# A change to a kernel

A Trainium2 kernel in Tile for eight cores. Each change is traced through the code before it is run; then its result is given, and at the end why.

## The inputs

From the reference program:

~~~python
kernel_name = 'mk_conv_preact_d4_conv_nhwc32_b369cd'
~~~

The reference program's inputs, by name, type and shape, before any split over the cores:

~~~text
x: bfloat16 [16, 224, 224, 32]
L0_conv_gamma: bfloat16 [32]
L0_conv_beta: bfloat16 [32]
L0_conv_moving_mean: bfloat16 [32]
L0_conv_moving_var: bfloat16 [32]
L1_conv_R_real: bfloat16 [32, 32, 32, 32]
L1_conv_R_imag: bfloat16 [32, 32, 32, 32]
L1_conv_W: bfloat16 [32, 32]
L1_conv_b: bfloat16 [32]
L2_conv_W: bfloat16 [7, 7, 1, 32]
L2_conv_b: bfloat16 [32]
L3_conv_R_real: bfloat16 [32, 32, 64, 64]
L3_conv_R_imag: bfloat16 [32, 32, 64, 64]
~~~

## The kernel

This version passes the check below.

~~~python
import math
import ml_dtypes
import numpy as np
import concourse.bass as bass
from concourse import mybir
from concourse.libnrt import (
    PhysicalAddress,
    get_dma_mask_from_physical,
    logical_to_physical_core_id,
)
from concourse.kernels.custom_comms.mesh import tile_mesh_alltoall_device
BF = mybir.dt.bfloat16
F32 = mybir.dt.float32
I32 = mybir.dt.int32
AL = mybir.AluOpType
AF = mybir.ActivationFunctionType
AX = mybir.AxisListType
GROUPS = [list(range(8))]
N = 224
J = 112
SCALES = (2, 4, 8, 16)
def input_shard_spec():
    ax = ("core_a", "core_b", "hbm")
    return {
        "x": (ax, None, None, None),
        "L1_conv_R_real": (None, None, ax, None),
        "L1_conv_R_imag": (None, None, ax, None),
        "L3_conv_R_real": (None, None, ax, None),
        "L3_conv_R_imag": (None, None, ax, None),
    }
def _row(t, r):
    if r < 56:
        h = 56 * t + r
    elif r < 59:
        h = 56 * t + r
    elif r < 62:
        h = 56 * t - 3 + (r - 59)
    else:
        return None
    return h if 0 <= h < N else None
def _in_row(u, p):
    if u == 0:
        return p if p < 123 else None
    if p < 112:
        return 112 + p
    return 101 + (p - 112) if p < 123 else None
def _zero_sum(m):
    b = m.astype(ml_dtypes.bfloat16).astype(np.float64)
    ulp = 2.0 ** (np.floor(np.log2(np.maximum(np.abs(b), 1e-30))) - 7)
    for k in range(1, m.shape[1]):
        used = set()
        for _ in range(40):
            e = b[:, k].sum()
            ok = [i for i in range(len(b)) if i not in used and ulp[i, k] <= abs(e) * 1.5 and b[i, k] != 0]
            if not ok or abs(e) < 1e-6:
                break
            i = min(ok, key=lambda i: abs(abs(e) - ulp[i, k]) + abs(b[i, k] - np.sign(e) * ulp[i, k] - m[i, k]) * 0.3)
            v = b[i, k] - np.sign(e) * ulp[i, k]
            if abs(e - np.sign(e) * ulp[i, k]) >= abs(e):
                break
            b[i, k] = float(np.float32(v).astype(ml_dtypes.bfloat16))
            used.add(i)
    return b
ALPHA2 = N / 256.0
def _consts():
    c = {}
    h = np.arange(N)
    s = 1.0 / 16.0
    for name, K in (("1", 32), ("3", 64)):
        a = np.arange(K)
        ang = 2 * np.pi * ((np.outer(h, a)) % N) / N
        Fm = np.stack([np.cos(ang) * s, -np.sin(ang) * s], -1).reshape(N, 2 * K)
        Fm = _zero_sum(Fm)
        Ft = np.zeros((128, 4, 2 * K))
        for q in range(2):
            for t in range(4):
                Ft[64 * q:64 * q + 56, t] = Fm[56 * t:56 * t + 56]
        c["F" + name] = Ft.reshape(128, -1)
        k = np.arange(K)[:, None]
        D = np.cos(np.pi * (h[None] + 0.5) * k / N) * np.where(k == 0, 1.0, math.sqrt(2.0)) / 16.0
        D = _zero_sum(D.T).T
        Dj = np.zeros((128, 2, K))
        for q in range(2):
            Dj[:J, q] = D[:, q::2].T
        c["D" + name] = Dj.reshape(128, -1)
        Dm = np.zeros((128, 2, J))
        for q in range(2):
            Dm[:K, q] = D[:, q::2]
        c["M" + name] = Dm.reshape(128, -1)
        w = np.where(a == 0, 1.0, 2.0)
        Gm = np.stack([np.cos(ang) * w * s, -np.sin(ang) * w * s], -1).reshape(N, 2 * K)
        if name == "1":
            G = np.zeros((128, 4, 64))
            for t in range(4):
                for r in range(64):
                    hh = _row(t, r)
                    if hh is not None:
                        G[:2 * K, t, r] = Gm[hh]
        else:
            G = np.zeros((128, 2, 128))
            for u in range(2):
                for t2 in range(2):
                    G[:, u, 64 * t2:64 * t2 + 56] = Gm[112 * u + 56 * t2:112 * u + 56 * t2 + 56].T
        c["G" + name] = G.reshape(128, -1)
    B = np.zeros((128, 4, 4, 64))
    sel = np.zeros((128, 4, 64))
    for t in range(4):
        for p in range(128):
            hi = _in_row(t // 2, p)
            if hi is None:
                continue
            for r in range(64):
                ho = _row(t, r)
                if ho is None:
                    continue
                sel[p, t, r] = hi == ho
                for k, sc in enumerate(SCALES):
                    lo = (sc - 1) // 2
                    B[p, t, k, r] = -lo <= hi - ho <= sc - 1 - lo
    c["B"] = B.reshape(128, -1)
    c["S"] = sel.reshape(128, -1)
    IK = np.zeros((128, 2, 64))
    for k, d in enumerate((-1.5, -0.5, 0.5, 1.5)):
        IK[64 * (k % 2):64 * (k % 2) + 64, k // 2] = np.eye(64) * d / (5 * math.log(2.0))
    c["IK"] = IK.reshape(128, -1)
    c["I"] = np.eye(128)
    S3 = np.zeros((128, 2, 64))
    S3[:64, 0] = np.eye(64)
    S3[64:, 1] = np.eye(64)
    c["S3"] = S3.reshape(128, -1)
    own = np.zeros((128, 1))
    own[0:56] = 1
    own[64:120] = 1
    c["own"] = own
    A = np.zeros((128, 56, 128))
    for ho in range(56):
        for par in range(2):
            for r in range(62):
                hi = r if r < 59 else r - 62
                dh = hi - ho + 3
                if 0 <= dh < 7:
                    A[par * 7 + dh, ho, par * 64 + r] = 1
    bf = np.concatenate([c[k] for k in ("F1", "F3", "D1", "D3", "M1", "M3", "G1", "G3", "B", "S", "IK", "I", "S3", "own")], 1)
    offs, o = {}, 0
    for k in ("F1", "F3", "D1", "D3", "M1", "M3", "G1", "G3", "B", "S", "IK", "I", "S3", "own"):
        offs[k] = (o, c[k].shape[1])
        o += c[k].shape[1]
    f = {}
    p = np.arange(128)
    f["I"] = np.eye(128)
    f["one"] = np.ones((128, 128))
    ch = np.arange(32)
    f["M32"] = ((p[:, None] % 32) // 2 == ch[None] // 2) / (2.0 * N * N)
    f["M16"] = ((p[:, None] % 32) // 2 == np.arange(16)[None]) * 1.0
    f["M16c"] = (p[:, None] // 8 == np.arange(16)[None]) * 1.0
    f["m4"] = (p[:, None] % 4 == np.arange(4)[None]) * 1.0
    f["sgn"] = np.where((p // 32) % 2 == 0, 1.0, -1.0)[:, None]
    mk = np.ones((128, 2))
    for q in range(2):
        mk[64 * q + 59:64 * q + 62, 0] = 0
        mk[64 * q + 56:64 * q + 59, 1] = 0
    f["edge"] = mk
    f["own"] = own
    f["eps"] = np.full((128, 1), 1e-7)
    ff = np.concatenate([f[k] for k in f], 1).astype(np.float32)
    foffs, o = {}, 0
    for k in f:
        foffs[k] = (o, f[k].shape[1])
        o += f[k].shape[1]
    return bf.astype(ml_dtypes.bfloat16), offs, ff, foffs, A[:14].reshape(14, -1).astype(ml_dtypes.bfloat16)
def kernel(tc, ins, outs):
    nc = tc.nc
    PS = bass.MemoryType.PSUM
    out = outs[0]
    pid = nc.sync.partition_id()
    pida = nc.scalar.partition_id()
    bfc, bo, f32c, fo, a_np = _consts()
    cb_d = nc.inline_tensor(bfc, name="cbf")
    cf_d = nc.inline_tensor(f32c, name="cf32")
    a_d = nc.inline_tensor(a_np, name="cband")
    V, S, T, P = nc.vector, nc.scalar, nc.tensor, nc.gpsimd
    ENG = [0]
    def mm(o, l, r, start=True, stop=True, pos=None):
        kw = {} if pos is None else {"tile_position": pos}
        T.matmul(o, l, r, start=start, stop=stop, **kw)
    def evac(o, i, eng=None):
        ENG[0] += 1
        if eng == "v" or (eng is None and ENG[0] % 2):
            V.tensor_copy(o, i)
        else:
            S.copy(o, i)
    with tc.tile_pool(name="const", bufs=1) as cp, tc.tile_pool(name="big", bufs=4, space=PS) as pb, tc.tile_pool(name="stat", bufs=2) as st, tc.tile_pool(name="dram", bufs=1, space=bass.MemoryType.DRAM) as dp:
        cb = cp.tile([128, bfc.shape[1]], BF, name="cb")
        cf = cp.tile([128, f32c.shape[1]], F32, name="cf")
        nc.scalar.dma_start(cb[:], cb_d[:])
        nc.scalar.dma_start(cf[:], cf_d[:])
        def cbv(k):
            o, n = bo[k]
            return cb[:, o:o + n]
        def cfv(k):
            o, n = fo[k]
            return cf[:, o:o + n]
        Ib = cbv("I")
        If = cfv("I")
        one = cfv("one")
        Bm = cbv("B").rearrange("p (t k r) -> p t k r", t=4, k=4)
        Sm = cbv("S").rearrange("p (t r) -> p t r", t=4)
        eps = cfv("eps")
        def rsqrt(dst, v, n, name):
            t_ = st.tile([128, n], F32, name="rs" + name)
            yi = dst[:].bitcast(I32)
            V.tensor_scalar(yi, v[:].bitcast(I32), 1, None, AL.logical_shift_right)
            V.tensor_scalar(yi, yi, -1, 0x5F375A00, AL.mult, AL.add)
            for _ in range(3):
                V.tensor_tensor(t_[:], dst[:], dst[:], AL.mult)
                V.tensor_tensor(t_[:], t_[:], v[:], AL.mult)
                V.tensor_scalar(t_[:], t_[:], -0.5, 1.5, AL.mult, AL.add)
                V.tensor_tensor(dst[:], dst[:], t_[:], AL.mult)
        X = [None, None]
        Xv = [None, None]
        XL = 32 * 4 * J
        def alloc_X(s, pool, **kw):
            X[s] = pool.tile([128, XL + 16], BF, name=f"X{s}", **kw)
            Xv[s] = X[s][:, :XL].rearrange("p (c t j) -> p c t j", c=32, t=4)
            V.memset(X[s][:, XL:], 0.0)
        alloc_X(0, cp)
        par = cp.tile([128, 4, 32], BF, name="par")
        for i, k in enumerate(("gamma", "beta", "moving_mean", "moving_var")):
            nc.gpsimd.dma_start(par[:, i, :], ins["L0_conv_" + k][:].unsqueeze(0).broadcast_to([128, 32]))
        Gc = cp.tile([128, 32], F32, name="Gc")
        Bc = cp.tile([128, 32], F32, name="Bc")
        gv = cp.tile([128, 32], F32, name="gv")
        V.tensor_scalar(gv[:], par[:, 3, :], 1e-3, None, AL.add)
        rsqrt(Gc, gv, 32, "G")
        V.tensor_tensor(Gc[:], Gc[:], par[:, 0, :], AL.mult)
        V.tensor_tensor(Bc[:], Gc[:], par[:, 2, :], AL.mult)
        V.tensor_tensor(Bc[:], par[:, 1, :], Bc[:], AL.subtract)
        bL1 = cp.tile([32, 1], BF, name="bL1")
        nc.gpsimd.dma_start(bL1[:], ins["L1_conv_b"][:].unsqueeze(1))
        b2 = cp.tile([128, 32], BF, name="b2")
        nc.gpsimd.dma_start(b2[:], ins["L2_conv_b"][:].unsqueeze(0).broadcast_to([128, 32]))
        b2s = cp.tile([128, 32], F32, name="b2s")
        V.tensor_scalar(b2s[:], b2[:], 2.25, None, AL.mult)
        wb = cp.tile([128, 128], BF, name="wb")
        w4 = cp.tile([128, 32], BF, name="w4")
        nc.gpsimd.dma_start(w4[:], ins["L1_conv_W"][:, :].unsqueeze(1).broadcast_to([32, 4, 32]))
        V.tensor_tensor(
            wb[:].rearrange("p (c t) -> p c t", t=4),
            w4[:].unsqueeze(2).broadcast_to([128, 32, 4]),
            cfv("m4").unsqueeze(1).broadcast_to([128, 32, 4]),
            AL.mult,
        )
        w1 = cp.tile([32, 32], BF, name="w1")
        nc.gpsimd.dma_start(w1[:], ins["L1_conv_W"][:, :])
        WT = cp.tile([32, 32], BF, name="WT")
        pw1 = pb.tile([32, 32], BF, name="pw1", tag="big")
        T.transpose(pw1[:], w1[:], Ib[0:32, 0:32])
        V.tensor_copy(WT[:], pw1[:])
        BD = cp.tile([128, 128], BF, name="BD")
        pw = pb.tile([128, 128], BF, name="pw", tag="big")
        T.transpose(pw[:], wb[:], Ib)
        V.tensor_copy(BD[:], pw[:])
        def rstd(mean, ex2, n, name):
            var = st.tile([128, n], F32, name="var" + name)
            V.tensor_tensor(var[:], mean, mean, AL.mult)
            V.tensor_tensor(var[:], ex2, var[:], AL.subtract)
            V.tensor_scalar(var[:], var[:], 0.0, 1e-5, AL.max, AL.add)
            r = st.tile([128, n], F32, name="r" + name)
            rsqrt(r, var, n, name)
            return var, r
        def L0_load(s, tag, eng):
            xin = mp.tile([128, 2, N, 32], BF, name=f"xin{s}", tag=tag)
            for u in range(2):
                for qt in range(4):
                    wsl = slice(56 * qt, 56 * qt + 56)
                    eng.dma_start(xin[0:112, u, wsl, :], ins["x"][s, 112 * u:112 * u + 112, wsl, :])
                lo = (112, 101)[u]
                eng.dma_start(xin[112:123, u], ins["x"][s, lo:lo + 11])
            return xin
        def L0_stats(s, xin, pool):
            gs = pb.tile([128, 2, 512], F32, name="gp", tag="big")
            gp, sp = gs[:, 0, 0:128], gs[:, 1, 0:1]
            n = 0
            for u in range(2):
                for b in range(56):
                    blk = xin[0:112, u, 4 * b:4 * b + 4, :].rearrange("p w c -> p (w c)")
                    mm(gp, blk, blk, start=n == 0, stop=n == 111)
                    mm(sp, blk, cbv("own")[0:1, :].broadcast_to([112, 1]) if False else onesb[0:112, :], start=n == 0, stop=n == 111)
                    n += 1
            s2 = pool.tile([128, 2], F32, name="s2")
            junk = pool.tile([128, 128], F32, name="junk")
            V.scalar_tensor_tensor(junk[:], gp, 1.0, If, AL.mult, AL.mult, accum_out=s2[:, 1:2])
            V.tensor_copy(s2[:, 0:1], sp)
            tmp = pool.tile([128, 64], F32, name="tmps")
            for k in range(2):
                V.tensor_scalar(tmp[:, 32 * k:32 * k + 32], cfv("M32"), s2[:, k:k + 1], None, AL.mult)
            tot = pb.tile([128, 64], F32, name="tot", tag="big")
            mm(tot[:], one, tmp[:])
            tots = pool.tile([128, 64], F32, name="tots")
            V.tensor_copy(tots[:], tot[:])
            mean = tots[:, 0:32]
            var, r = rstd(mean, tots[:, 32:64], 32, "0")
            ext = pool.tile([128, 64], F32, name="ext")
            V.memset(ext[:], 0.0)
            xq = xin[0:112].rearrange("p u (q w) c -> p (u q) (w c)", q=4)
            tr = [pool.tile([128, 1792], BF, name="tr%d" % k) for k in range(2)]
            OPS = (AL.max, AL.min)
            for i in range(1, 8):
                for k, op in enumerate(OPS):
                    V.tensor_tensor(tr[k][0:112], xq[:, 0] if i == 1 else tr[k][0:112], xq[:, i], op)
            w = 28
            while w >= 7:
                for k, op in enumerate(OPS):
                    a = tr[k]
                    V.tensor_tensor(a[0:112, 0:32 * w], a[0:112, 0:32 * w], a[0:112, 32 * w:64 * w], op)
                w //= 2
            for k, op in enumerate(OPS):
                V.tensor_reduce(
                    ext[0:112, 32 * k:32 * k + 32], tr[k][0:112, 0:224].rearrange("p (w c) -> p c w", c=32), AX.X, op
                )
            et = pb.tile([64, 128], F32, name="et", tag="big")
            T.transpose(et[:, 0:112], ext[0:112, :], If[0:112, 0:112])
            ev = pool.tile([64, 1], F32, name="ev")
            V.tensor_reduce(ev[0:32], et[0:32, 0:112], AX.X, AL.max)
            V.tensor_reduce(ev[32:64], et[32:64, 0:112], AX.X, AL.min)
            dg = pool.tile([64, 64], F32, name="dg")
            V.tensor_scalar(dg[:], If[0:64, 0:64], ev[:], None, AL.mult)
            eb = pb.tile([128, 64], F32, name="eb", tag="big")
            mm(eb[:], one[0:64, :], dg[:])
            nx = pool.tile([128, 64], F32, name="nx")
            for k in range(2):
                V.tensor_tensor(nx[:, 32 * k:32 * k + 32], eb[:, 32 * k:32 * k + 32], mean, AL.subtract)
                V.tensor_tensor(nx[:, 32 * k:32 * k + 32], nx[:, 32 * k:32 * k + 32], r[:], AL.mult)
            mx = pool.tile([128, 1], F32, name="mx")
            mn = pool.tile([128, 1], F32, name="mn")
            V.tensor_reduce(mx[:], nx[:, 0:32], AX.X, AL.max)
            V.tensor_reduce(mn[:], nx[:, 32:64], AX.X, AL.min)
            di = pool.tile([128, 1], F32, name="di")
            V.tensor_tensor(di[:], mx[:], mn[:], AL.subtract)
            V.tensor_scalar(di[:], di[:], 1e-7, None, AL.add)
            V.reciprocal(di[:], di[:])
            mn2 = pool.tile([128, 1], F32, name="mn2")
            V.tensor_scalar(mn2[:], mn[:], 1.0 + 2e-6, None, AL.mult)
            Ac = pool.tile([128, 32], F32, name="Ac")
            V.tensor_scalar(Ac[:], r[:], di[:], None, AL.mult)
            tau = pool.tile([128, 32], F32, name="tau")
            V.reciprocal(tau[:], r[:])
            V.tensor_scalar(tau[:], tau[:], mn2[:], None, AL.mult)
            V.tensor_tensor(tau[:], tau[:], mean, AL.add)
            return tau, Ac
        def L0_main(s, xin, tau, Ac, pool, cgs):
            for cg in cgs:
                for ci in range(4):
                    c = 4 * cg + ci
                    V.tensor_scalar(
                        zr[0:123, ci, :, 8:232], xin[0:123, :, :, c], tau[0:123, c:c + 1], Ac[0:123, c:c + 1], AL.subtract, AL.mult
                    )
                z = zr[0:123].rearrange("p c u w -> p (c u) w")
                ss = [pool.tile([128, 8, 240], BF, name="s%dt" % k, bufs=2) for k in (2, 4, 8)]
                s2, s4, s8 = [x[0:123] for x in ss]
                V.tensor_tensor(s2[:, :, 0:239], z[:, :, 0:239], z[:, :, 1:240], AL.add)
                V.tensor_tensor(s4[:, :, 1:238], s2[:, :, 0:237], s2[:, :, 2:239], AL.add)
                s16 = pool.tile([128, 8, 240], BF, name="s16t", bufs=1)[0:123]
                P.tensor_tensor(s8[:, :, 3:236], s4[:, :, 1:234], s4[:, :, 5:238], AL.add)
                P.tensor_tensor(s16[:, :, 7:232], s8[:, :, 3:228], s8[:, :, 11:236], AL.add)
                sv = [x.rearrange("p (c u) w -> p c u w", u=2) for x in (s2, s4, s8, s16)]
                Ls = []
                for kp in range(2):
                    L = pool.tile([128, 2, 4, 4, J], BF, name="L", bufs=3)
                    for q in range(2):
                        for u in range(2):
                            m = pb.tile([128, 2, 512], F32, name="m", tag="big")
                            for t2 in range(2):
                                for k2 in range(2):
                                    k = 2 * kp + k2
                                    o = 8 + q
                                    mm(
                                        m[64 * k2:64 * k2 + 64, t2, 0:448],
                                        Bm[0:123, 2 * u + t2, k, :],
                                        sv[k][:, :, u, o:o + 223:2],
                                        pos=(0, 64 * k2),
                                    )
                            S.activation(
                                L[:, q, :, 2 * u:2 * u + 2, :].rearrange("p c t j -> p t c j"),
                                m[:, :, 0:448].rearrange("p t (c j) -> p t c j", c=4),
                                AF.Ln,
                                bias=eps[:, 0:1],
                            )
                    Ls.append(L)
                for ch in range(2):
                    nm = pb.tile([128, 2, 512], F32, name="nm", tag="big")
                    for b in range(2):
                        ci = 2 * ch + b
                        c = 4 * cg + ci
                        for kp in range(2):
                            for q in range(2):
                                mm(
                                    nm[64 * q:64 * q + 64, b, 0:448],
                                    DG[:, c, kp, :],
                                    Ls[kp][:, q, ci].rearrange("p t j -> p (t j)"),
                                    start=kp == 0,
                                    stop=False,
                                    pos=(0, 64 * q),
                                )
                        for t in range(4):
                            for q in range(2):
                                mm(
                                    nm[64 * q:64 * q + 64, b, t * J:(t + 1) * J],
                                    Sm[0:123, t, :],
                                    xin[0:123, t // 2, q:q + 223:2, c],
                                    start=False,
                                    stop=t == 3,
                                    pos=(0, 64 * q),
                                )
                        dst = X[s][:, 448 * c:448 * c + 448]
                        if b == 0:
                            V.tensor_scalar(dst, nm[:, b, 0:448], Bc[:, c:c + 1], None, AL.add)
                        else:
                            S.activation(dst, nm[:, b, 0:448], AF.Identity, bias=Bc[:, c:c + 1])
        onesb = cp.tile([128, 1], BF, name="onesb")
        V.memset(onesb[:], 1.0)
        with tc.tile_pool(name="main", bufs=1, reuse_waits="tile") as mp:
            W = [None]
            def sumsq(s, name):
                acc = st.tile([128, 16], F32, name="acc")
                for g in range(16):
                    xs_ = X[s][:, 896 * g:896 * g + 896]
                    if g % 2 == 0:
                        sq = mp.tile([128, 896], BF, name="sqA", tag="sqA")
                        S.activation(sq[:], xs_, AF.Square, accum_out=acc[:, g:g + 1])
                    else:
                        sq = mp.tile([128, 896], BF, name="sqV", tag="sqV")
                        V.scalar_tensor_tensor(sq[:], xs_, 1.0, xs_, AL.mult, AL.mult, accum_out=acc[:, g:g + 1])
                accm = st.tile([128, 16], F32, name="accm")
                V.tensor_scalar(accm[:], acc[:], cfv("own"), 1.0 / (2.0 * N * N), AL.mult, AL.mult)
                return accm
            def finish(accm, lhs, sums, name):
                tot = pb.tile([128, 32], F32, name="gtot", tag="big")
                mm(tot[:, 0:16], lhs, sums)
                mm(tot[:, 16:32], one, accm[:])
                tots = st.tile([128, 32], F32, name="gtots")
                V.tensor_copy(tots[:], tot[:])
                _, r = rstd(tots[:, 0:16], tots[:, 16:32], 16, "g" + name)
                return tots[:, 0:16], r
            def gstats(s, name):
                accm = sumsq(s, name)
                ps = pb.tile([128, 32], F32, name="gst", tag="big")
                own = cbv("own")
                for g in range(16):
                    for b in range(7):
                        mm(ps[:, g:g + 1], X[s][:, 896 * g + 128 * b:896 * g + 128 * b + 128], own, start=b == 0, stop=b == 6)
                sv = st.tile([128, 16], F32, name="sv")
                V.tensor_scalar(sv[:], ps[:, 0:16], 1.0 / (2.0 * N * N), None, AL.mult)
                return finish(accm, one, sv[:], name)
            def perpart(v, name, mk="M16"):
                j = st.tile([128, 16], F32, name="pj")
                o = st.tile([128, 1], F32, name=name)
                V.scalar_tensor_tensor(j[:], v, 1.0, cfv(mk), AL.mult, AL.mult, accum_out=o[:])
                return o
            def fwd(s, L, K, gl):
                accm = sumsq(s, L)
                Fm = cbv("F" + L).rearrange("p (t a) -> p t a", t=4)
                Dv = cbv("D" + L).rearrange("p (q k) -> p q k", q=2)
                Tt = mp.tile([128, 2, 2 * K, 32], BF, name="Tt", tag="T")
                nch = 512 // (2 * K)
                for cc in range(32 // nch):
                    tp = pb.tile([128, 2, 512], F32, name="tp", tag="big")
                    for ci in range(nch):
                        c = cc * nch + ci
                        for t in range(4):
                            for q in range(2):
                                base = (c * 4 + t) * J
                                mm(
                                    tp[:, q, ci * 2 * K:(ci + 1) * 2 * K],
                                    X[s][64 * q:64 * q + 56, base:base + 128],
                                    Fm[64 * q:64 * q + 56, t, :],
                                    start=t == 0,
                                    stop=t == 3,
                                    pos=(64 * q, 0),
                                )
                    for q in range(2):
                        evac(
                            Tt[0:J, q, :, cc * nch:(cc + 1) * nch].rearrange("p a c -> p c a"),
                            tp[0:J, q, :].rearrange("p (c a) -> p c a", c=nch),
                        )
                Vs = (mp if L == "1" else W[0]).tile([128, 8, gl * K], BF, name="Vs" + L, tag="Vs" + L, bufs=2)
                Vf = Vs[:].rearrange("p d f -> p (d f)")
                G = K // 2
                gpt = min(G, 1024 // K)
                for gg in range(G // gpt):
                    vp = pb.tile([128, 2, 512], F32, name="vp", tag="big")
                    vf = vp[:].rearrange("p b f -> p (b f)")
                    for gi in range(gpt):
                        g = gg * gpt + gi
                        for q in range(2):
                            mm(
                                vf[:, gi * K:gi * K + K],
                                Tt[0:J, q, 4 * g:4 * g + 4, :].rearrange("p a c -> p (a c)"),
                                Dv[0:J, q, :],
                                start=q == 0,
                                stop=q == 1,
                            )
                    if gg == 0:
                        dc = st.tile([32, 1], F32, name="dc")
                        V.tensor_copy(dc[:], vf[0:32, 0:1])
                        sums = st.tile([32, 16], F32, name="sums")
                        V.tensor_scalar(sums[:], cfv("M16")[0:32], dc[:], 128.0 / (N * N), AL.mult, AL.mult)
                        mean, r = finish(accm, one[0:32], sums[:], L)
                        rp = perpart(r[:], "rp" + L)
                        rpc = perpart(r[:], "rpc" + L, "M16c")
                        mpp = perpart(mean, "mp" + L)
                        rm = st.tile([128, 1], F32, name="rm" + L)
                        V.tensor_tensor(rm[:], rp[:], mpp[:], AL.mult)
                        V.tensor_scalar(rp[:], rp[:], ALPHA2 ** -2, None, AL.mult)
                    V.tensor_scalar(Vf[:, gg * gpt * K:(gg + 1) * gpt * K], vf[:, 0:gpt * K], rp[:], None, AL.mult)
                    if gg == 0:
                        rms = st.tile([128, 1], F32, name="rms" + L)
                        V.tensor_scalar(rms[:], rm[:], N / ALPHA2, None, AL.mult)
                        V.tensor_scalar(Vf[0:32, 0:1], vf[0:32, 0:1], rp[0:32], rms[0:32], AL.mult, AL.subtract)
                Vr = (mp if L == "1" else W[0]).tile([128, 8, gl * K], BF, name="Vr" + L, tag="Vr" + L, bufs=2)
                tile_mesh_alltoall_device(tc, Vr[:], Vs[:], replica_groups=GROUPS)
                return rpc, rm, Vr
            def mix(s, L, K, gl, Rq, Vr):
                npair = gl * K
                Yr = (mp if L == "1" else W[0]).tile([128, 8, npair], BF, name="Yr" + L, tag="Vs" + L, bufs=2)
                ppt = min(npair, 128)
                for h in range(npair // ppt):
                    yp = pb.tile([128, 2, 512], F32, name="yp", tag="big")
                    yf = yp[:].rearrange("p b f -> p (b f)")
                    for pi in range(ppt):
                        pr = h * ppt + pi
                        for k2 in range(2):
                            sl = slice(64 * k2, 64 * k2 + 64)
                            mm(yf[sl, 8 * pi:8 * pi + 8], Rq[sl, pr, :], Vr[sl, :, pr], pos=(64 * k2, 64 * k2))
                    evac(
                        Yr[:, :, h * ppt:(h + 1) * ppt],
                        yf[:, 0:8 * ppt].rearrange("p (r i) -> p i r", i=8),
                    )
                Y = (mp if L == "1" else W[0]).tile([128, 8, npair], BF, name="Y" + L, tag="Vr" + L, bufs=2)
                tile_mesh_alltoall_device(tc, Y[:], Yr[:], replica_groups=GROUPS)
                return Y
            def inv_u(s, L, K, Y):
                G = K // 2
                Yg = Y[:].rearrange("p d (g k) -> p (d g) k", k=K)
                Yt = mp.tile([128, 32, 2 * K], BF, name="Yt", tag="R1")
                gpt = 8
                for gg in range(G // gpt):
                    yp = pb.tile([128, 8, 128], BF, name="ytp", tag="big")
                    for gi in range(gpt):
                        T.transpose(yp[0:K, gi, :], Yg[:, gg * gpt + gi, :], Ib)
                    evac(
                        Yt[0:K, :, gg * gpt * 4:(gg + 1) * gpt * 4].rearrange("p i a -> p a i"),
                        yp[0:K].rearrange("p g (a i) -> p (g a) i", i=32),
                    )
                U = mp.tile([128, 32, 224], BF, name="U", tag="T")
                Mv = cbv("M" + L)
                for i4 in range(8):
                    up = pb.tile([128, 2, 512], F32, name="up", tag="big")
                    for ii in range(4):
                        i = 4 * i4 + ii
                        mm(up[0:2 * K, ii // 2, (ii % 2) * 224:(ii % 2) * 224 + 224], Yt[0:K, i, :], Mv[0:K, :], pos=(0, 0))
                    evac(
                        U[0:2 * K, 4 * i4:4 * i4 + 4, :].rearrange("p (b i) w -> p b (i w)", b=2),
                        up[0:2 * K, :, 0:448],
                    )
                return U
            def build_R(L, K, gl):
                npair = gl * K
                Rq = (mp if L == "1" else W[0]).tile([128, npair, 64], BF, name="Rq" + L, tag="R" + L)
                re, im = ins[f"L{L}_conv_R_real"], ins[f"L{L}_conv_R_imag"]
                for g in range(gl):
                    for v, order in enumerate(((re, im), (im, re))):
                        rn = W[0].tile([128, 32, K], BF, name="rn", tag="xT", bufs=2)
                        for k2 in range(2):
                            for ri in range(2):
                                p0 = 64 * k2 + 32 * ri
                                nc.sync.dma_start(
                                    rn[p0:p0 + 32], order[ri][:, :, 2 * g + k2, :].rearrange("i j b -> j i b")
                                )
                        dst = Rq[:, g * K:(g + 1) * K, 32 * v:32 * v + 32]
                        src = rn[:].rearrange("p i b -> p b i")
                        if v == 0:
                            S.activation(dst, src, AF.Copy, scale=cfv("sgn")[:, 0:1])
                        else:
                            V.tensor_copy(dst, src)
                return Rq
            def build_band():
                ws = cp.tile([14, 4, 2, 32], BF, name="ws")
                V.memset(ws[:], 0.0)
                at = mp.tile([14, 56, 128], BF, name="at", tag="T")
                nc.sync.dma_start(at[:].rearrange("p a b -> p (a b)"), a_d[:])
                for par_ in range(2):
                    for q in range(2):
                        for s4 in range(4):
                            dw = 2 * (s4 - 2 + q) + par_ - q + 3
                            if 0 <= dw < 7:
                                nc.sync.dma_start(ws[7 * par_:7 * par_ + 7, s4, q, :], ins["L2_conv_W"][:, dw, 0, :])
                band = mp.tile([128, 256, 64], BF, name="band", tag="xinB")
                P.memset(band[:, :, 56:64], 0.0)
                for h4 in range(14):
                    bp = pb.tile([128, 4, 256], F32, name="bp", tag="big")
                    for hh in range(4):
                        mm(bp[:, hh, :], at[:, 4 * h4 + hh, :], ws[:].rearrange("p s q c -> p (s q c)"))
                    evac(band[:, :, 4 * h4:4 * h4 + 4].rearrange("p m h -> p h m"), bp[:])
                return band
            def inv1(s, rp, rm, U):
                G1 = cbv("G1").rearrange("p (t r) -> p t r", t=4)
                BDs = st.tile([128, 128], BF, name="BDs")
                V.tensor_scalar(BDs[:], BD[:], rp[:], None, AL.mult)
                for jb in range(7):
                    tp = pb.tile([128, 16, 128], BF, name="xtp", tag="big")
                    for ji in range(16):
                        j = 16 * jb + ji
                        T.transpose(tp[:, ji, :], X[s][:, j:j + 127 * J + 1:J], Ib)
                    xT = W[0].tile([128, 16, 128], BF, name="xT", tag="xT", bufs=2)
                    evac(xT[:], tp[:], "s")
                    for j8 in range(2):
                        j0 = 16 * jb + 8 * j8
                        vp = pb.tile([128, 2, 512], F32, name="v1", tag="big")
                        vv = vp[:].rearrange("p b (c t j) -> p b c t j", c=32, t=4)
                        for b in range(2):
                            for ji in range(4):
                                mm(vv[:, b, :, :, ji], xT[:, 8 * j8 + 4 * b + ji, :], BDs[:], start=ji == 0, stop=False)
                        for b in range(2):
                            for t in range(4):
                                for q in range(2):
                                    j1 = q * J + j0 + 4 * b
                                    mm(
                                        vv[64 * q:64 * q + 64, b, :, t, :],
                                        G1[0:64, t, :],
                                        U[0:64, :, j1:j1 + 4],
                                        start=False,
                                        stop=t == 3,
                                        pos=(0, 64 * q),
                                    )
                        for b in range(2):
                            j1 = j0 + 4 * b
                            xv = X[s][:, :XL].rearrange("p (x j) -> p x j", j=J)[:, :, j1:j1 + 4]
                            V.scalar_tensor_tensor(
                                xv, vp[:, b].rearrange("p (x j) -> p x j", j=4), 0.0, xv, AL.max, AL.add
                            )
            def betafix(Y, rm):
                rmb = st.tile([128, 1], BF, name="rmb")
                V.tensor_copy(rmb[:], rm[:])
                pbt = pb.tile([32, 1], F32, name="pbt", tag="big")
                mm(pbt[:], WT[:], rmb[0:32, :], pos=(0, 0))
                bt = st.tile([32, 1], F32, name="bt")
                V.tensor_tensor(bt[:], bL1[:], pbt[:], AL.subtract)
                V.tensor_scalar(bt[:], bt[:], N / ALPHA2, None, AL.mult)
                V.tensor_scalar(Y[0:32, 0, 0:1], Y[0:32, 0, 0:1], bt[:], None, AL.add)
            def L2(s, band):
                mean, r = gstats(s, "2")
                sc = st.tile([128, 16], F32, name="sc2")
                V.tensor_scalar(sc[:], r[:], 2.25, None, AL.mult)
                for cg in range(4):
                    xm = W[0].tile([128, 8, 4, 116], BF, name="xm", tag="mid", bufs=2)
                    P.memset(xm[:, :, :, 0:2], 0.0)
                    P.memset(xm[:, :, :, 114:116], 0.0)
                    for c2 in range(4):
                        g = 4 * cg + c2
                        cs = slice(2 * c2, 2 * c2 + 2)
                        src = Xv[s][:, 2 * g:2 * g + 2]
                        mg = mean[:, g:g + 1]
                        V.tensor_scalar(xm[:, cs, 1:3, 2:114], src[:, :, 1:3], mg, None, AL.subtract)
                        for e, t in enumerate((0, 3)):
                            V.tensor_scalar(
                                xm[:, cs, t, 2:114], src[:, :, t], mg, cfv("edge")[:, e:e + 1], AL.subtract, AL.mult
                            )
                    for c4 in range(2):
                        y = W[0].tile([128, 4, 4 * J], BF, name="y2", tag="xT", bufs=2)
                        for cp2 in range(2):
                            cv = pb.tile([128, 2, 512], F32, name="cv", tag="big")
                            for b in range(2):
                                c8 = 4 * c4 + 2 * cp2 + b
                                c = 8 * cg + c8
                                for s4 in range(4):
                                    for q in range(2):
                                        pofs = s4 - 2 + q
                                        mm(
                                            cv[64 * q:64 * q + 64, b, 0:448],
                                            band[:, (s4 * 2 + q) * 32 + c, :],
                                            xm[:, c8, :, 2 + pofs:2 + pofs + J],
                                            start=s4 == 0,
                                            stop=s4 == 3,
                                            pos=(0, 64 * q),
                                        )
                                S.activation(
                                    y[:, 2 * cp2 + b, :],
                                    cv[:, b, 0:448],
                                    AF.Relu,
                                    bias=b2s[:, c:c + 1],
                                    scale=sc[:, c // 2:c // 2 + 1],
                                )
                        x0 = 3584 * cg + 1792 * c4
                        xv = X[s][:, x0:x0 + 1792]
                        V.tensor_tensor(xv, xv, y[:].rearrange("p c f -> p (c f)"), AL.add)
            stage = dp.tile([8, 7, 112, 1792], BF, name="stage")
            def out_piece(s, U, pc, O):
                u, w0 = pc // 4, 56 * (pc % 4)
                G3 = cbv("G3").rearrange("p (u r) -> p u r", u=2)
                S3 = cbv("S3").rearrange("p (q r) -> p q r", q=2)
                for bs in ((0, 1), (2, 3)):
                    bs = [b for b in bs if 8 * b < 28]
                    op = pb.tile([128, 2, 512], F32, name="op", tag="big")
                    blk = []
                    for bi, b in enumerate(bs):
                        nj = min(8, 28 - 8 * b)
                        ov = op[:, bi, 0:64 * nj].rearrange("p (j q c) -> p j q c", j=nj, q=2)
                        blk.append((ov, w0 // 2 + 8 * b, nj))
                    for ov, j0, nj in blk:
                        for q in range(2):
                            mm(
                                ov[:, :, q, :],
                                G3[:, u, :],
                                U[:, :, q * J + j0:q * J + j0 + nj].rearrange("p c j -> p j c"),
                                start=q == 0,
                                stop=False,
                            )
                    for ov, j0, nj in blk:
                        for q in range(2):
                            for t2 in range(2):
                                mm(
                                    ov[64 * t2:64 * t2 + 64, :, q, :],
                                    S3[:, q, :],
                                    Xv[s][:, :, 2 * u + t2, j0:j0 + nj].rearrange("p c j -> p j c"),
                                    start=False,
                                    stop=q == 1,
                                    pos=(0, 64 * t2),
                                )
                    n = sum(64 * x[2] for x in blk)
                    evac(
                        O[:, 16 * bs[0]:16 * bs[0] + n // 32, :].rearrange("p w c -> p (w c)"),
                        op[:].rearrange("p b f -> p (b f)")[:, 0:n],
                    )
            def store_own(s, pc, O):
                u, w0 = pc // 4, 56 * (pc % 4)
                for t2 in range(2):
                    r0 = 112 * u + 56 * t2
                    nc.scalar.dma_start(
                        out[s, r0:r0 + 56, w0:w0 + 56, :].rearrange("h w c -> h (w c)"),
                        O[64 * t2:64 * t2 + 56].rearrange("p w c -> p (w c)"),
                        cond=pida == 0,
                    )
            def send(cc, sem, dsts, srcs, first, sync):
                for di, src in enumerate(srcs):
                    for arm in tc.SwitchCoreId([mybir.EngineType.Pool], n=128):
                        lg = arm.logical
                        me = lg % 8
                        if me == 0:
                            if first and di == 0:
                                cc.wait_entry_barrier(synchronizes=sync)
                            continue
                        dst = logical_to_physical_core_id(lg - me, arm.node_id_4, trn_type="TRN2")
                        pa_ = PhysicalAddress.from_phys(dst)
                        mask = get_dma_mask_from_physical(int(arm) % 128, dst)
                        NENG[me] = bin(mask).count("1")
                        cc.remote_dma(
                            dsts(me - 1, di),
                            src,
                            remote_sem=sem,
                            pid=pa_.pnc,
                            routing_id=pa_.rid,
                            dma_engine_mask=mask,
                        )
            def arrive(cc, sem, acq, n=1):
                for arm in tc.SwitchCoreId([mybir.EngineType.Pool], n=128):
                    if arm.logical % 8 == 0:
                        cc.wait_inc(sem, 2 * n * sum(NENG[1:]), acquire=acq)
            def halves(O):
                return [O[64 * t2:64 * t2 + 56].rearrange("p w c -> p (w c)") for t2 in range(2)]
            def L3_out_dram(s, U):
                with tc.collective(replica_groups=GROUPS, shared_outs=[stage[:]], sems=4, stream="od") as cc:
                    for pc in range(8):
                        u, w0 = pc // 4, 56 * (pc % 4)
                        O = W[0].tile([128, 56, 32], BF, name="O", tag="xT", bufs=2)
                        out_piece(s, U, pc, O)
                        store_own(s, pc, O)
                        send(
                            cc,
                            cc.sems[pc // 2],
                            lambda k, t2: stage[pc, k, 56 * t2:56 * t2 + 56, :],
                            halves(O),
                            pc == 0,
                            [stage[:]],
                        )
                    for pp in range(4):
                        arrive(cc, cc.sems[pp], [stage[2 * pp:2 * pp + 2]], 2)
                for pc in range(8):
                    u, w0 = pc // 4, 56 * (pc % 4)
                    nc.sync.dma_start(
                        out[2 + s:16:2, 112 * u:112 * u + 112, w0:w0 + 56, :].rearrange("k h w c -> k h (w c)"),
                        stage[pc],
                        cond=pid == 0,
                    )
            def L3_out_sbuf(s, U, pool, bufs):
                for pc in range(8):
                    u, w0 = pc // 4, 56 * (pc % 4)
                    O = pool.tile([128, 56, 32], BF, name="O", tag="O", bufs=3)
                    out_piece(s, U, pc, O)
                    store_own(s, pc, O)
                    sg = bufs[pc % len(bufs)]
                    with tc.collective(replica_groups=GROUPS, shared_outs=[sg[:, :, :]], sems=1, alternate_barrier_sems=True) as cc:
                        send(
                            cc,
                            cc.sems[0],
                            lambda k, t2: sg[64 * t2:64 * t2 + 56, k, :],
                            halves(O),
                            True,
                            [sg[:, :, :]],
                        )
                        arrive(cc, cc.sems[0], [sg[:, :, :]])
                    for t2 in range(2):
                        r0 = 112 * u + 56 * t2
                        nc.sync.dma_start(
                            out[2 + s:16:2, r0:r0 + 56, w0:w0 + 56, :].rearrange("k h w c -> h k (w c)"),
                            sg[64 * t2:64 * t2 + 56, :, :],
                            cond=pid == 0,
                        )
            NENG = [0] * 8
            f1, Y1, f3, Y3 = [None] * 2, [None] * 2, [None] * 2, [None] * 2
            xs = [L0_load(0, "xinA", nc.sync), None]
            with tc.tile_pool(name="phA", bufs=1) as pa:
                W[0] = pa
                DG = pa.tile([128, 32, 2, 64], BF, name="DG")
                zr = pa.tile([128, 4, 2, 240], BF, name="zr")
                P.memset(zr[:], 0.0)
                for c in range(32):
                    S.activation(DG[:, c].rearrange("p k r -> p (k r)"), cbv("IK"), AF.Copy, scale=Gc[:, c:c + 1])
                xs[1] = L0_load(1, "xinB", nc.scalar)
                ta = L0_stats(0, xs[0], pa)
                Rq1 = build_R("1", 32, 2)
                L0_main(0, xs[0], ta[0], ta[1], pa, range(0, 4))
                tb = L0_stats(1, xs[1], pa)
                L0_main(0, xs[0], ta[0], ta[1], pa, range(4, 8))
                alloc_X(1, mp, tag="xinA")
                f1[0] = fwd(0, "1", 32, 2)
                Y1[0] = mix(0, "1", 32, 2, Rq1, f1[0][2])
                L0_main(1, xs[1], tb[0], tb[1], pa, range(8))
            with tc.tile_pool(name="phB", bufs=1, reuse_waits="tile") as pB:
                W[0] = pB
                f1[1] = fwd(1, "1", 32, 2)
                band = build_band()
                Rq3 = build_R("3", 64, 4)
                Y1[1] = mix(1, "1", 32, 2, Rq1, f1[1][2])
                def stage1(s):
                    rpc, rm, _ = f1[s]
                    betafix(Y1[s], rm)
                    inv1(s, rpc, rm, inv_u(s, "1", 32, Y1[s]))
                stage1(0)
                L2(0, band)
                f3[0] = fwd(0, "3", 64, 4)
                stage1(1)
                Y3[0] = mix(0, "3", 64, 4, Rq3, f3[0][2])
                L2(1, band)
                L3_out_dram(0, inv_u(0, "3", 64, Y3[0]))
                f3[1] = fwd(1, "3", 64, 4)
                Y3[1] = mix(1, "3", 64, 4, Rq3, f3[1][2])
                U1 = inv_u(1, "3", 64, Y3[1])
            with tc.tile_pool(name="phC", bufs=1, reuse_waits="tile") as pC:
                sgs = [pC.tile([128, 7, 1792], BF, name=f"sg{i}") for i in range(2)]
                sgs = [t_[:] for t_ in sgs]
                sgs.append(mp.tile([128, 7, 1792], BF, name="sgB", tag="xinB")[:])
                sgs.append(X[0][:, 0:12544].rearrange("p (k f) -> p k f", k=7))
                L3_out_sbuf(1, U1, pC, sgs)
~~~

## The check

Each version is built for the chip and then run in the instruction-level simulator with its race detector on. The run must end, and the outputs must be finite and agree with the reference within bounds. A version can fail by a data race, a semaphore race, a deadlock, NaN or inf, wrong values, a read of memory that it has not written, or a refusal by the build. The simulator fills memory that was never written with NaN and refuses most reads of bytes that still belong to an earlier tile. Tile gives a tile its slot at its first write; tiles of one tag take their slots in the order in which the code first writes them, while other ready work may be reordered; a deadlock over slots is found when the kernel is built. The race detector takes semaphore waits and drains, with what follows from them, as order. Queue order serves between TensorE's matmuls and transposes, except in the row-tile case below; on another engine it does not order a compute instruction's write after an earlier compute instruction's read, whatever the distance. It also counts as data races, when nothing orders them, two engines on one PSUM bank and 32-partition quadrant, reads included; two matmuls from different row tiles of one tiling mode into one bank and quadrant; and two Pool instructions in which different Q7 cores both read or both write the same 16 partitions, the cores being counted from each operand's start partition. A wait on an engine's compute instruction covers its earlier compute instructions. Most reads of SBUF or PSUM bytes last written under another tensor's name are refused, padding included.

## Change 1, to the kernel above

~~~diff
--- before.py
+++ after.py
@@ -270,14 +270,15 @@
             return var, r
         def L0_load(s, tag, eng):
             xin = mp.tile([128, 2, N, 32], BF, name=f"xin{s}", tag=tag)
+            yield xin
             for u in range(2):
                 for qt in range(4):
                     wsl = slice(56 * qt, 56 * qt + 56)
                     eng.dma_start(xin[0:112, u, wsl, :], ins["x"][s, 112 * u:112 * u + 112, wsl, :])
                 lo = (112, 101)[u]
                 eng.dma_start(xin[112:123, u], ins["x"][s, lo:lo + 11])
-            return xin
-        def L0_stats(s, xin, pool):
+            yield xin
+        def L0_stats(s, xin, pool, hold=None):
             gs = pb.tile([128, 2, 512], F32, name="gp", tag="big")
             gp, sp = gs[:, 0, 0:128], gs[:, 1, 0:1]
             n = 0
@@ -308,6 +309,10 @@
             for i in range(1, 8):
                 for k, op in enumerate(OPS):
                     V.tensor_tensor(tr[k][0:112], xq[:, 0] if i == 1 else tr[k][0:112], xq[:, i], op)
+                if hold is not None and i == 4:
+                    V.tensor_copy(
+                        hold[0:112, :, 0:N:56, 0], tr[0][0:112, 0:8].rearrange("p (u q) -> p u q", u=2)
+                    )
             w = 28
             while w >= 7:
                 for k, op in enumerate(OPS):
@@ -413,10 +418,7 @@
                                     pos=(0, 64 * q),
                                 )
                         dst = X[s][:, 448 * c:448 * c + 448]
-                        if b == 0:
-                            V.tensor_scalar(dst, nm[:, b, 0:448], Bc[:, c:c + 1], None, AL.add)
-                        else:
-                            S.activation(dst, nm[:, b, 0:448], AF.Identity, bias=Bc[:, c:c + 1])
+                        V.tensor_scalar(dst, nm[:, b, 0:448], Bc[:, c:c + 1], None, AL.add)
         onesb = cp.tile([128, 1], BF, name="onesb")
         V.memset(onesb[:], 1.0)
         with tc.tile_pool(name="main", bufs=1, reuse_waits="tile") as mp:
@@ -425,7 +427,7 @@
                 acc = st.tile([128, 16], F32, name="acc")
                 for g in range(16):
                     xs_ = X[s][:, 896 * g:896 * g + 896]
-                    if g % 2 == 0:
+                    if g % (4 if name == "1" and s == 0 else 2) == 0:
                         sq = mp.tile([128, 896], BF, name="sqA", tag="sqA")
                         S.activation(sq[:], xs_, AF.Square, accum_out=acc[:, g:g + 1])
                     else:
@@ -603,11 +605,11 @@
                         mm(bp[:, hh, :], at[:, 4 * h4 + hh, :], ws[:].rearrange("p s q c -> p (s q c)"))
                     evac(band[:, :, 4 * h4:4 * h4 + 4].rearrange("p m h -> p h m"), bp[:])
                 return band
-            def inv1(s, rp, rm, U):
+            def inv1(s, rp, U, jbs):
                 G1 = cbv("G1").rearrange("p (t r) -> p t r", t=4)
                 BDs = st.tile([128, 128], BF, name="BDs")
                 V.tensor_scalar(BDs[:], BD[:], rp[:], None, AL.mult)
-                for jb in range(7):
+                for jb in jbs:
                     tp = pb.tile([128, 16, 128], BF, name="xtp", tag="big")
                     for ji in range(16):
                         j = 16 * jb + ji
@@ -818,7 +820,7 @@
                         )
             NENG = [0] * 8
             f1, Y1, f3, Y3 = [None] * 2, [None] * 2, [None] * 2, [None] * 2
-            xs = [L0_load(0, "xinA", nc.sync), None]
+            xs = [list(L0_load(0, "xinA", nc.sync))[0], None]
             with tc.tile_pool(name="phA", bufs=1) as pa:
                 W[0] = pa
                 DG = pa.tile([128, 32, 2, 64], BF, name="DG")
@@ -826,8 +828,10 @@
                 P.memset(zr[:], 0.0)
                 for c in range(32):
                     S.activation(DG[:, c].rearrange("p k r -> p (k r)"), cbv("IK"), AF.Copy, scale=Gc[:, c:c + 1])
-                xs[1] = L0_load(1, "xinB", nc.scalar)
-                ta = L0_stats(0, xs[0], pa)
+                ld1 = L0_load(1, "xinB", nc.sync)
+                xs[1] = next(ld1)
+                ta = L0_stats(0, xs[0], pa, hold=xs[1])
+                next(ld1)
                 Rq1 = build_R("1", 32, 2)
                 L0_main(0, xs[0], ta[0], ta[1], pa, range(0, 4))
                 tb = L0_stats(1, xs[1], pa)
@@ -838,21 +842,27 @@
                 L0_main(1, xs[1], tb[0], tb[1], pa, range(8))
             with tc.tile_pool(name="phB", bufs=1, reuse_waits="tile") as pB:
                 W[0] = pB
-                f1[1] = fwd(1, "1", 32, 2)
-                band = build_band()
-                Rq3 = build_R("3", 64, 4)
-                Y1[1] = mix(1, "1", 32, 2, Rq1, f1[1][2])
-                def stage1(s):
+                def stage1(s, parts):
                     rpc, rm, _ = f1[s]
                     betafix(Y1[s], rm)
-                    inv1(s, rpc, rm, inv_u(s, "1", 32, Y1[s]))
-                stage1(0)
+                    U = inv_u(s, "1", 32, Y1[s])
+                    for part in parts:
+                        inv1(s, rpc, U, part)
+                        yield
+                for _ in stage1(0, [range(7)]):
+                    pass
+                band = build_band()
+                f1[1] = fwd(1, "1", 32, 2)
                 L2(0, band)
+                Y1[1] = mix(1, "1", 32, 2, Rq1, f1[1][2])
+                Rq3 = build_R("3", 64, 4)
                 f3[0] = fwd(0, "3", 64, 4)
-                stage1(1)
+                st1 = stage1(1, [range(0, 3), range(3, 7)])
+                next(st1)
                 Y3[0] = mix(0, "3", 64, 4, Rq3, f3[0][2])
+                next(st1)
+                L3_out_dram(0, inv_u(0, "3", 64, Y3[0]))
                 L2(1, band)
-                L3_out_dram(0, inv_u(0, "3", 64, Y3[0]))
                 f3[1] = fwd(1, "3", 64, 4)
                 Y3[1] = mix(1, "3", 64, 4, Rq3, f3[1][2])
                 U1 = inv_u(1, "3", 64, Y3[1])
~~~

### Trace

1. Hunks in the diff's order.
 - `L0_load` becomes a generator: it yields `xin` before its DMAs and again after them.
 - `L0_stats` gains `hold`. After `i == 4` a VectorE copy goes from `tr[0]` into `hold` (the xinB tile).
 - `L0_main`: both halves of `nm` are now evacuated by VectorE into `X[s]`.
 - `sumsq`: for name "1" and s 0, the ScalarE share is g % 4 == 0 instead of g % 2.
 - `inv1` takes `(s, rp, U, jbs)` and loops over `jbs`.
 - Phase A: slab 0 is loaded through `list(...)[0]`; slab 1 goes on `nc.sync`, with its DMAs traced after `L0_stats(0)`.
 - Phase B: `stage1` is a generator. `stage1(0)`, `build_band`, `fwd(1,"1")`, `L2(0)`, `mix(1,"1")` and `build_R("3")` are reordered. `stage1(1)` is split round `mix(0,"3")`, and `L3_out_dram` precedes `L2(1)`. Tags touched include T, R1, xinB, xT, Vs1, Vr1, Vs3, Vr3.

2. Generators. `list(L0_load(0, ...))[0]` runs the body to its end, so all slab 0 loads are traced, and element 0 is the tile. `next(ld1)` returns the tile with no DMA issued; the second `next(ld1)` traces all ten loads and stops at `yield xin`. Nothing is lost. `next(st1)` runs `betafix`, `inv_u` and `range(0, 3)`; the second runs `range(3, 7)` and stops at the yield. All seven jb values are covered and StopIteration is never raised.

3. `hold` copy. Does it have a legal shape, and does its value survive? `hold[0:112, :, 0:N:56, 0]` takes w = 0, 56, 112, 168, giving [112, 2, 4]. The source `tr[0][0:112, 0:8]` viewed as "(u q)" is also [112, 2, 4], bf16 in SBUF. At i == 4, `tr[0]` was written through k = 0 of this trip. The copied bytes are at partitions 0..111, and the later loads `xin[0:112, u, wsl, :]` cover every w and c there. Tile tracks the WAW, so the loads wait for the copy and overwrite it. This only delays the load; the values of slab 1 are right. xinB's first write is now this copy, still before `band`.

4. `L0_main` evacuation. VectorE reads one PSUM tensor, with the pointer scalar `Bc` in SBUF, and writes bf16 to SBUF. That is the form b == 0 already had, and it computes nm + Bc just as Identity with bias does. Closed.

5. `sumsq`. For g = 0, 4, 8, 12 ScalarE fills `acc[:, g]`; for the other twelve VectorE does. All sixteen columns are written, so the `accm` read is covered. Tags sqA and sqV are still written in code order.

6. `inv1` split. Trip jb reads and writes only j in 16jb..16jb+15, so between jb 2 and jb 3 nothing in `X[1]` is left half done. `BDs` comes twice from `st` with two buffers, each from the same `BD` and `rp`. Between the parts, `mix(0,"3")` allocates Yr3 and Y3 and no T tile, so U of slab 1 keeps its slot. `rm` was unused in `inv1`. Closed.

7. Phase B order, tag R1. Who holds it? `build_R` writes `Rq = (mp if L == "1" else W[0]).tile(..., tag="R" + L)`, so `Rq1` is in `mp` under "R1". `inv_u` writes `Yt = mp.tile([128, 32, 2 * K], BF, name="Yt", tag="R1")`. The pool is opened with `tc.tile_pool(name="main", bufs=1, reuse_waits="tile")`, and neither call gives `bufs`, so the tag has one slot.
 Before the change, the readers of `Rq1` were `mix(0,"1")` and `mix(1,"1")`, both ahead of `stage1(0)`. Now `stage1(0)` is traced first, and `mix(1, "1", 32, 2, Rq1, f1[1][2])` comes after `L2(0, band)`. Its line `mm(yf[sl, 8 * pi:8 * pi + 8], Rq[sl, pr, :], ...)` still reads `Rq1`.

8. Could `mix(1,"1")` be brought forward by the scheduler, freeing the slot before `Yt` needs it? It reads Vr from `fwd(1,"1")`. That Vr comes from `Vs`, which comes from `vp`, whose matmuls read `Tt`. `Tt` is `mp.tile(..., tag="T")`, also one slot. In code order the T tiles run: Tt of fwd(0), U of `stage1(0)`, `at` of `build_band`, Tt of fwd(1). First writes in a tag follow code order, so Tt of fwd(1) cannot be written before U of `stage1(0)`. U is filled by `evac` from `up`, whose matmul reads `Yt[0:K, i, :]`.
 The chain is therefore: Yt's first write waits for release of `Rq1`; the release waits for `mix(1,"1")`; that waits for Tt of fwd(1); that waits for U of stage1(0); and that waits for Yt. The cycle holds on any schedule.

9. Could the release of `Rq1` come earlier, after `mix(0,"1")`? A release depends on all accessors of the tile, and `mix(1)` is one of them. The same `Rq1` object is passed and nothing rebuilds it, so no early release exists.

10. Remaining places. Vr1 with two buffers: Vr(0), Y(0), Vr(1), Y(1). Y(0) is read by `inv_u(0)` before Y(1) is written, and Vr(0) is finished in `mix(0)`. Closed.
 Vs1 runs the same way. xinB: xin1, band, sgB; `band` is last read in `L2(1)`, before phase C. Closed.
 T later: Tt3(0), U of stage1(1), U of inv_u(0,"3"), Tt3(1), U1; each earlier one has its last reader before the next writer in code. R1 later holds only Yt tiles, each used inside its own `inv_u`. `L3_out_dram(0)` before `L2(1)` uses X[0] and U only; xT tiles O and y2 keep code order.

11. Weighing. The `hold` copy, the evacuation, the `sumsq` split and the `inv1` split all close. The one fault is the single R1 slot: `Yt` of `stage1(0)` is put ahead of the last reader of `Rq1`, and that reader sits behind `stage1(0)` through tag T. It does not depend on timing, and it is met while slots are assigned, before any run. The forecast is a deadlock over slots found by the build.

Verdict before the run: it deadlocks (chance of passing: 3 in 100).

### Result

The version deadlocked.

~~~text
concourse.bass_interp.DeadlockException: Deadlock detected!
Tile Yt_3277 (needed by I-3287, InstTensorCopy from kernel.py::191) is waiting for a slot of tag 'R1' of pool 'main' (bufs=1); all of that tag's slots are held by Rq1_541.
Tile xm_4721 (needed by I-4722, InstMemset from kernel.py::659) is waiting for a slot of tag 'mid' of pool 'phB' (bufs=2); all of that tag's slots are held by xm_4531, xm_4626.
If the tiles on a line above must be live at the same time, raise bufs= for their tag or give some of them another tag.
Core 0, ins I-3300, InstMatmult from kernel.py::185 deadlocked waiting for instruction I-3287, InstTensorCopy from kernel.py::191 to complete in instruction I-3300
Core 0, ins I-3300, InstMatmult from kernel.py::185 deadlocked waiting for instruction I-3297, InstTensorCopy from kernel.py::189 to complete in instruction I-3300
Core 0, ins I-3301, InstMatmult from kernel.py::185 deadlocked waiting for instruction I-3287, InstTensorCopy from kernel.py::191 to complete in instruction I-3301
Core 0, ins I-3301, InstMatmult from kernel.py::185 deadlocked waiting for instruction I-3297, InstTensorCopy from kernel.py::189 to complete in instruction I-3301
Core 0, ins I-3301, InstMatmult from kernel.py::185 deadlocked waiting for instruction I-3300, InstMatmult from kernel.py::185 to start in instruction I-3301
Core 0, ins I-3302, InstMatmult from kernel.py::185 deadlocked waiting for instruction I-3300, InstMatmult from kernel.py::185 to start in instruction I-3302
Core 0, ins I-3303, InstMatmult from kernel.py::185 deadlocked waiting for instruction I-328
~~~

## Trying a fix

Steps 7 and 8 found this: Yt_3277 of `stage1(0)` waits on 'R1' of 'main' (bufs=1), held by Rq1_541. The 'mid' line likely follows from it; the message is cut. Layer 1's Yt needs a slot apart from Rq1; phB's "xT" slots have its 4096 bytes and keep the reordering.

~~~diff
--- before.py
+++ after.py
@@ -545,5 +545,8 @@
                 G = K // 2
                 Yg = Y[:].rearrange("p d (g k) -> p (d g) k", k=K)
-                Yt = mp.tile([128, 32, 2 * K], BF, name="Yt", tag="R1")
+                if L == "1":
+                    Yt = W[0].tile([128, 32, 2 * K], BF, name="Yt", tag="xT", bufs=2)
+                else:
+                    Yt = mp.tile([128, 32, 2 * K], BF, name="Yt", tag="R1")
                 gpt = 8
                 for gg in range(G // gpt):
~~~

With K = 32, Yt takes 32 * 64 * 2 = 4096 bytes, exactly an xT tile, so no space is added. Its last readers precede the next xT tiles in code, and the layer 3 Yt tiles take R1 after `mix(1, "1")`, the last reader of Rq1. The remaining risk is a second fault in the new order of phase B, such as in a collective, that the deadlock hid; the slot orders recounted show none. Chance of passing: 85 in 100.

The patched version passed the check.

The pass confirms that a slot apart from `Rq1` cures the deadlock, with the new order of phase B kept; the patched version was not run on a chip. It gives up some freedom on "xT": `Yt` of `stage1(1)` now also waits for a slot that earlier `rn` and `y2` tiles used. Another place to mend is the order of calls, with `fwd(1,"1")` and `mix(1,"1")` before `stage1(0)`, which takes back part of the change.

## Why change 1 failed

Two rules of Tile decide the case: tiles of one tag are first written in code order, and a slot is free only after the last accessor of its tile. The slot counts are in the code. Before the change, `fwd(1,"1")` and `mix(1,"1")` stood ahead of `stage1(0)`, so every reader of `Rq1` was traced before the first `Yt`.

On a chip. The build stops while the instructions are being ordered, so no program exists and nothing reaches a chip.

The trace in hindsight. Steps 7 and 8 decided it and hold: step 7 put `Yt` and `Rq1` in the single slot, and step 8 closed the cycle through tag T. Step 9 ruled out an early release. The message adds a second waiting tile, `xm`, which the trace did not list. It likely follows from the first wait, and the patched version, which leaves tag "mid" alone, passed. That version also carries the copy into `hold`, the all-VectorE evacuation, the `sumsq` split and the split `inv1`, so these hold together under the check; no run tested one of them alone.

To carry over. When stages are reordered, list for each tag its slots and its tiles in the new code order. Check that no accessor of a tile that must give up its slot depends, through data or through the slots of another tag, on the tile that waits for that slot.
